# Rescheduling the work around the feed-forward block: slot work issued ahead on Pool and Vector, the coupling affine moved to Scalar, the last half-update deferred

A Trainium2 kernel in raw Bass, reviewed for correctness before it was run.

## The reference

~~~python
import numpy as np
import jax
import jax.numpy as jnp
def _softmax(x, axis=-1):
    return jax.nn.softmax(x, axis=axis)
def _gelu(x):
    return jax.nn.gelu(x, approximate=True)
def _silu(x):
    return jax.nn.silu(x)
def _sigmoid(x):
    return jax.nn.sigmoid(x)
def _layernorm(x, axis=-1, eps=1e-05):
    m = jnp.mean(x, axis=axis, keepdims=True)
    v = jnp.var(x, axis=axis, keepdims=True)
    return (x - m) / jnp.sqrt(v + eps)
def _scatter_add(tgt, idx, src, axis=0):
    return tgt.at[idx].add(src)
def _segment_sum(src, seg, n):
    return jax.ops.segment_sum(src, seg, n)
kernel_name = 'mk_xattn_ffn_d1_seqx_r4_727180'
def setup_inputs(seed: int=0):
    np.random.seed(seed)
    _w = jnp.asarray
    def _rec_inputs():
        import jax
        import jax.numpy as jnp
        _rk = jax.random.key(seed)
        x = 7.22e-05 + 1 * jax.random.normal(jax.random.fold_in(_rk, 1), (64, 256, 256), jnp.float32)
        _lenS = 256 - jax.random.randint(jax.random.fold_in(_rk, 7), (64,), 0, max(1, 256 // 4) + 1, jnp.int32)
        _lenS2 = 120 - jax.random.randint(jax.random.fold_in(_rk, 8), (64,), 0, max(1, 120 // 4) + 1, jnp.int32)
        _ctx_1024P = jax.random.normal(jax.random.fold_in(_rk, 11), (64, 16, 256), jnp.float32)
        _ctx_1024c = jax.random.dirichlet(jax.random.fold_in(_rk, 511), 0.3 * jnp.ones((16,), jnp.float32), (64, 120))
        _ctx_1024t = jnp.einsum('bsk,bkd->bsd', _ctx_1024c, _ctx_1024P)
        _ctx_1024t = _ctx_1024t * jax.lax.rsqrt(jnp.mean(jnp.square(_ctx_1024t)) + 1e-12) * 0.953939
        ctx_1024 = 4.13588e-05 + 0.999923 * (_ctx_1024t + 0.3 * jax.random.normal(jax.random.fold_in(_rk, 611), (64, 120, 256), jnp.float32))
        _validS = jnp.arange(256)[None, :] < _lenS[:, None]
        _validS2 = jnp.arange(120)[None, :] < _lenS2[:, None]
        _causal = jnp.tril(jnp.ones((256, 256), dtype=bool))
        mask_Bx1xS2_bk0 = jnp.logical_not(jnp.broadcast_to(_validS2[:, None, :], (64, 1, 120)))
        return (x, ctx_1024, mask_Bx1xS2_bk0)
    x, ctx_1024, mask_Bx1xS2_bk0 = _rec_inputs()
    def _L0_xattn_setup():
        import jax, jax.numpy as jnp
        import numpy as np
        B, S, E, H = (4, 512, 256, 16)
        DH = E // H
        def _make_heads(v, n_heads):
            b, n, e = v.shape
            return jnp.moveaxis(v.reshape(b, n, n_heads, e // n_heads), -2, 0)
        key = jax.random.key(seed)
        k1, k2, k3, k4, k5 = jax.random.split(key, 5)
        return {'query': jax.random.normal(k1, (B, S, E), dtype=jnp.float32), 'key': jax.random.normal(k2, (B, S, E), dtype=jnp.float32), 'value': jax.random.normal(k3, (B, S, E), dtype=jnp.float32), 'mask': jax.random.randint(k4, (B, 1, S), 0, 2).astype(bool), 'W_out': jax.random.normal(k5, (E, E), dtype=jnp.float32) / np.sqrt(E), 'scale': jnp.asarray(1.0, dtype=jnp.float32), 'log_C': jnp.asarray(np.log(10.0), dtype=jnp.float32)}
    _L0_xattn_all = _L0_xattn_setup()
    _L0_xattn_in = {k: v for k, v in _L0_xattn_all.items() if k in ('W_out', 'scale', 'log_C')}
    del _L0_xattn_all
    def _L0_ffn_setup():
        import jax, jax.numpy as jnp
        import numpy as np
        B, S, DIM = (4, 1024, 256)
        BASE_COUPLING = 0.1
        NUM_CYCLES = 3
        def _gelu(x):
            return jax.nn.gelu(x, approximate=False)
        def _coupling_net(h, w1, b1, w2, b2, w3, b3, w4, b4):
            h = _gelu(h @ w1 + b1)
            h = _gelu(h @ w2 + b2)
            h = _gelu(h @ w3 + b3)
            return jax.nn.sigmoid(h @ w4 + b4)
        def _global_net(h, w1, b1, w2, b2, w3, b3):
            h = _gelu(h @ w1 + b1)
            h = _gelu(h @ w2 + b2)
            return jax.nn.sigmoid(h @ w3 + b3)
        def _twist(x):
            o_r, o_i, p_r, p_i = jnp.split(x, 4, axis=-1)
            return jnp.concatenate([p_r, -p_i, -o_r, o_i], axis=-1)
        key = jax.random.key(seed)
        ks = jax.random.split(key, 9)
        d = DIM
        def w(k, fan_in, fan_out):
            return jax.random.normal(k, (fan_in, fan_out), dtype=jnp.float32) / np.sqrt(fan_in).astype(np.float32)
        inp = {'x': jax.random.normal(ks[0], (B, S, d), dtype=jnp.float32)}
        cn_dims = [(d, d), (d, d // 2), (d // 2, d // 4), (d // 4, 1)]
        for i, (a, b) in enumerate(cn_dims):
            inp[f'cn_w{i + 1}'] = w(ks[1 + i], a, b)
            inp[f'cn_b{i + 1}'] = jnp.zeros((b,), dtype=jnp.float32)
        gc_dims = [(d, d // 2), (d // 2, d // 4), (d // 4, 1)]
        for i, (a, b) in enumerate(gc_dims):
            inp[f'gc_w{i + 1}'] = w(ks[5 + i], a, b)
            inp[f'gc_b{i + 1}'] = jnp.zeros((b,), dtype=jnp.float32)
        inp['adaptive_range'] = jnp.full((1,), 0.2, dtype=jnp.float32)
        return inp
    _L0_ffn_all = _L0_ffn_setup()
    _L0_ffn_in = {k: v for k, v in _L0_ffn_all.items() if k in ('cn_w1', 'cn_b1', 'cn_w2', 'cn_b2', 'cn_w3', 'cn_b3', 'cn_w4', 'cn_b4', 'gc_w1', 'gc_b1', 'gc_w2', 'gc_b2', 'gc_w3', 'gc_b3', 'adaptive_range')}
    del _L0_ffn_all
    return {'x': x, 'ctx_1024': ctx_1024, 'mask_Bx1xS2_bk0': mask_Bx1xS2_bk0, 'L0_xattn_W_out': _L0_xattn_in['W_out'], 'L0_xattn_scale': _L0_xattn_in['scale'], 'L0_xattn_log_C': _L0_xattn_in['log_C'], 'L0_ffn_cn_w1': _L0_ffn_in['cn_w1'], 'L0_ffn_cn_b1': _L0_ffn_in['cn_b1'], 'L0_ffn_cn_w2': _L0_ffn_in['cn_w2'], 'L0_ffn_cn_b2': _L0_ffn_in['cn_b2'], 'L0_ffn_cn_w3': _L0_ffn_in['cn_w3'], 'L0_ffn_cn_b3': _L0_ffn_in['cn_b3'], 'L0_ffn_cn_w4': _L0_ffn_in['cn_w4'], 'L0_ffn_cn_b4': _L0_ffn_in['cn_b4'], 'L0_ffn_gc_w1': _L0_ffn_in['gc_w1'], 'L0_ffn_gc_b1': _L0_ffn_in['gc_b1'], 'L0_ffn_gc_w2': _L0_ffn_in['gc_w2'], 'L0_ffn_gc_b2': _L0_ffn_in['gc_b2'], 'L0_ffn_gc_w3': _L0_ffn_in['gc_w3'], 'L0_ffn_gc_b3': _L0_ffn_in['gc_b3'], 'L0_ffn_adaptive_range': _L0_ffn_in['adaptive_range']}
def reference(x, ctx_1024, mask_Bx1xS2_bk0, L0_xattn_W_out, L0_xattn_scale, L0_xattn_log_C, L0_ffn_cn_w1, L0_ffn_cn_b1, L0_ffn_cn_w2, L0_ffn_cn_b2, L0_ffn_cn_w3, L0_ffn_cn_b3, L0_ffn_cn_w4, L0_ffn_cn_b4, L0_ffn_gc_w1, L0_ffn_gc_b1, L0_ffn_gc_w2, L0_ffn_gc_b2, L0_ffn_gc_w3, L0_ffn_gc_b3, L0_ffn_adaptive_range):
    import jax
    import jax.numpy as jnp
    def _L0_xattn_ref(query, key, value, mask, W_out, scale, log_C):
        import jax, jax.numpy as jnp
        import numpy as np
        B, S, E, H = (4, 512, 256, 16)
        DH = E // H
        def _make_heads(v, n_heads):
            b, n, e = v.shape
            return jnp.moveaxis(v.reshape(b, n, n_heads, e // n_heads), -2, 0)
        q = _make_heads(query, H)
        k = _make_heads(key, H)
        v = _make_heads(value, H)
        d_k = q.shape[-1]
        u = jnp.einsum('hbqd,hbkd->hbqk', q, k) * scale / np.sqrt(d_k)
        logits = jnp.tanh(u) * jnp.exp(log_C)
        logits = jnp.where(mask, -jnp.inf, logits)
        attn = jax.nn.softmax(logits, axis=-1)
        out_heads = jnp.einsum('hbqk,hbkd->hbqd', attn, v)
        out = jnp.moveaxis(out_heads, 0, -2).reshape(query.shape)
        return out @ W_out.T
    def _L0_ffn_ref(x, cn_w1, cn_b1, cn_w2, cn_b2, cn_w3, cn_b3, cn_w4, cn_b4, gc_w1, gc_b1, gc_w2, gc_b2, gc_w3, gc_b3, adaptive_range):
        import jax, jax.numpy as jnp
        import numpy as np
        B, S, DIM = (4, 1024, 256)
        BASE_COUPLING = 0.1
        NUM_CYCLES = 3
        def _gelu(x):
            return jax.nn.gelu(x, approximate=False)
        def _coupling_net(h, w1, b1, w2, b2, w3, b3, w4, b4):
            h = _gelu(h @ w1 + b1)
            h = _gelu(h @ w2 + b2)
            h = _gelu(h @ w3 + b3)
            return jax.nn.sigmoid(h @ w4 + b4)
        def _global_net(h, w1, b1, w2, b2, w3, b3):
            h = _gelu(h @ w1 + b1)
            h = _gelu(h @ w2 + b2)
            return jax.nn.sigmoid(h @ w3 + b3)
        def _twist(x):
            o_r, o_i, p_r, p_i = jnp.split(x, 4, axis=-1)
            return jnp.concatenate([p_r, -p_i, -o_r, o_i], axis=-1)
        global_context = x.mean(axis=1, keepdims=True)
        gf = _global_net(global_context, gc_w1, gc_b1, gc_w2, gc_b2, gc_w3, gc_b3)
        out = x
        for _ in range(NUM_CYCLES):
            tf = _coupling_net(out, cn_w1, cn_b1, cn_w2, cn_b2, cn_w3, cn_b3, cn_w4, cn_b4)
            combined = 0.7 * gf + 0.3 * tf
            coupling = BASE_COUPLING + adaptive_range * (combined - 0.5) * 2.0
            out = out + coupling * _twist(out)
        return out
    x = x + _L0_xattn_ref(_layernorm(x, axis=-1), ctx_1024, ctx_1024, mask_Bx1xS2_bk0, L0_xattn_W_out, L0_xattn_scale, L0_xattn_log_C)
    x = x + _L0_ffn_ref(_layernorm(x, axis=-1), L0_ffn_cn_w1, L0_ffn_cn_b1, L0_ffn_cn_w2, L0_ffn_cn_b2, L0_ffn_cn_w3, L0_ffn_cn_b3, L0_ffn_cn_w4, L0_ffn_cn_b4, L0_ffn_gc_w1, L0_ffn_gc_b1, L0_ffn_gc_w2, L0_ffn_gc_b2, L0_ffn_gc_w3, L0_ffn_gc_b3, L0_ffn_adaptive_range)
    return x
_drawn_inputs = setup_inputs
def setup_inputs(seed=0):
    import zlib
    import numpy as np
    out = dict(_drawn_inputs(seed))
    spreads = {'L0_ffn_cn_b1': (0.0, 2.0),
     'L0_ffn_cn_b2': (0.0, 2.0),
     'L0_ffn_cn_b3': (0.0, 2.0),
     'L0_ffn_gc_b1': (0.0, 0.8),
     'L0_ffn_gc_b2': (0.0, 2.0)}
    factors = {'L0_ffn_cn_w1': 8.0,
     'L0_ffn_cn_w2': 8.0,
     'L0_ffn_cn_w3': 6.771,
     'L0_ffn_cn_w4': 7.833,
     'L0_ffn_gc_w1': 6.431,
     'L0_ffn_gc_w2': 6.558,
     'L0_ffn_gc_w3': 4.946}
    for name, (base, spread) in spreads.items():
        noise = np.random.default_rng([zlib.crc32(name.encode()), seed]).standard_normal(out[name].shape)
        drawn = base * np.exp(spread * noise) if base else spread * noise
        out[name] = jnp.asarray(drawn.astype(out[name].dtype))
    for name, factor in factors.items():
        out[name] = (out[name] * factor).astype(out[name].dtype)
    return out
~~~

## The kernel before

This version passed the check below.

Parts that the change does not touch are left out, as marked.

~~~python
from contextlib import ExitStack
import concourse.bass as bass
from concourse import mybir
ALU = mybir.AluOpType
ACT = mybir.ActivationFunctionType
AX = mybir.AxisListType
F32 = mybir.dt.float32
F16 = mybir.dt.float16
U8 = mybir.dt.uint8
P = 128
EPS = 1e-5
MASKED = -1e30
EXP_ROOM = 64.0
Q_SCALE = 256.0
K_SCALE = 256.0
TINY = 1e-30
class Waits:
    def __init__(self, eng):
        self.eng, self.seen = eng, {}
    def __call__(self, sem, n):
        if n > self.seen.get(sem.name, 0):
            self.eng.wait_ge(sem, n)
            self.seen[sem.name] = n
def xattn_ffn_kernel(nc, x, ctx, mask, W_out, scale, log_C,
                     cn_w1, cn_b1, cn_w2, cn_b2, cn_w3, cn_b3, cn_w4, cn_b4,
                     gc_w1, gc_b1, gc_w2, gc_b2, gc_w3, gc_b3, adaptive_range, out):
    NB, S, E = x.shape
    KEYS = ctx.shape[1]
    H, DH = 16, 16
    TT = S // P
    EK = E // P
    PAIRS = H // 2
    HG = 4
    NG = H // HG
    SLOT = 2 * DH
    M2, M3 = cn_w2.shape[1], cn_w3.shape[1]
    G1, G2 = gc_w1.shape[1], gc_w2.shape[1]
    GROUP = 8
    CB = 4
    CT = CB * S
    HALF = CT // 2
    CYCLES = 3
    NORM_LAG = 3
    LAG = 4
    XR = 16
    NLOAD = 4
    BANK = 512
    NGROUPS = NB // GROUP
    with ExitStack() as stack:
        def sb(name, shape, dt=F32):
            return stack.enter_context(nc.sbuf_tensor(name, shape, dt))
        def sem(name):
            return stack.enter_context(nc.semaphore(name))
# ... lines 54 to 76 left out
        sign_ar = sb("sign_ar", [P, 1])
        cs_tok = sb("cs_tok", [P, 1])
        cs_glob = sb("cs_glob", [P, 1])
        cs_base = sb("cs_base", [P, 1])
        clip = sb("clip", [P, 1])
        shift = sb("shift", [P, 1])
        u_scale = sb("u_scale", [P, 1])
        mask_u8 = sb("mask_u8", [NB, KEYS], U8)
        mask_f = sb("mask_f", [NB, KEYS])
        exp_bias = sb("exp_bias", [KEYS, NB])
        xy = sb("xy", [P, XR, TT * E])
        cbuf = sb("cbuf", [KEYS, NLOAD, E])
# ... lines 89 to 115 left out
        f_hat = sb("f_hat", [P, TT, E])
        f_t = sb("f_t", [P, EK, GROUP * S])
        f_sum = sb("f_sum", [P, EK, GROUP])
        h1 = sb("h1", [P, 2, EK, CT])
        h2 = sb("h2", [P, 2, CT])
        h3 = sb("h3", [P, 2, HALF])
        coup = sb("coup", [P, 2, CT])
        move = sb("move", [P, EK, CT])
        gh1 = sb("gh1", [P, GROUP])
        gh2 = sb("gh2", [P, GROUP])
        gth = sb("gth", [P, GROUP])
        cs_batch = sb("cs_batch", [P, GROUP])
        ps = stack.enter_context(nc.psum_tensor("ps", [P, 8, BANK], F32))
        ps_flat = ps[:].rearrange("p b n -> p (b n)")
        SCORE_BANKS = ((0, 1), (2, 3))
        PV_BANKS = (4, 5)
        TR_BANK = 6
        X_BANK = 7
# ... lines 134 to 177 left out
        s_l3, s_h3 = sem("s_l3"), sem("s_h3")
        s_l4, s_th = sem("s_l4"), sem("s_th")
        s_coup = sem("s_coup")
        s_move = sem("s_move")
        s_upd = sem("s_upd")
        s_glob, s_gact, s_gcs = sem("s_glob"), sem("s_gact"), sem("s_gcs")
        s_back = sem("s_back")
        s_res = sem("s_res")
# ... lines 186 to 203 left out
        ]
        for n, one in enumerate((scale, log_C, cn_b4, gc_b3, adaptive_range)):
            weight_loads.append((scal[:, n:n + 1], one.partition_broadcast(P)))
        n_weights = 16 * len(weight_loads)
        def slots():
            for i in range(-2, NB + LAG + 1):
                yield "attention", i
                done = i - LAG
                if done >= 0 and (done + 1) % GROUP == 0:
                    yield "ffn", done // GROUP
        def passes(g):
            n = g * CYCLES * 2
            for cyc in range(CYCLES):
                yield cyc, n + 2 * cyc, n + 2 * cyc + 1
        @block.sync
        def _(eng):
# ... lines 220 to 232 left out
            def store(b):
                wait(s_res, b + 1)
                eng.dma_start(out[b].rearrange("(p t) e -> p (t e)", t=TT), xy[:, b % XR, :]) \
                   .then_inc(s_st[b % XR], 16)
            late = []
            for kind, i in slots():
                if kind != "attention":
                    late = list(range(i * GROUP, (i + 1) * GROUP))
                    continue
                for b in late[:2]:
                    store(b)
                late = late[2:]
                if i == -2:
                    load(0)
# ... lines 247 to 249 left out
                    load(2)
                elif 0 <= i + 4 < NB and i >= -1:
                    load(i + 4)
            for b in late:
                store(b)
            for n in range(XR):
                eng.wait_ge(s_st[n], 16 * (NB // XR))
        @block.gpsimd
        def _(eng):
# ... lines 259 to 271 left out
            def prepare(b):
# ... lines 273 to 275 left out
                wait(s_rstd, b)
                eng.tensor_scalar(var1[:], mv1[:, b % 2, :, 1], EPS, None, ALU.add).then_inc(s_var, 1)
                wait(s_qhat, 2 * b)
                eng.tensor_scalar(neg_mean1[:], mv1[:, b % 2, :, 0], -1.0, None, ALU.mult).then_inc(s_mean, 1)
                wait(s_var, b + 1)
                eng.tensor_tensor(rstd1[:, b % 2, :], var1[:], minus_half[:], ALU.pow).then_inc(s_rstd, 1)
                wait(s_ldc[b % NLOAD], 16 * (b // NLOAD + 1))
                if b >= 3:
                    wait(s_pv, 2 * (b - 2))
                eng.tensor_scalar(va[:, b % 3, :, 0:DH], cbuf[:, b % NLOAD, :].rearrange("k (h d) -> k h d", d=DH),
                                  1.0, None, ALU.mult).then_inc(s_va, 1)
            def query_hat(b):
                wait(s_rstd, b + 1)
                wait(s_mean, b + 1)
                wait(s_qlo, b)
                for t in range(TT):
                    eng.tensor_scalar(q_hat[:, t, :], xy[:, b % XR, t * E:(t + 1) * E],
                                      neg_mean1[:, t:t + 1], rstd1[:, b % 2, t:t + 1],
                                      ALU.add, ALU.mult).then_inc(s_qhat, 1)
            def key_hat(b):
                wait(s_kinv, b + 1)
                wait(s_klo, b)
                eng.tensor_scalar(k_hat[:], cbuf[:, b % NLOAD, :], k_inv[:, 0:1], K_SCALE, ALU.mult, ALU.mult) \
                   .then_inc(s_khat, 1)
            def norm_2(b):
                wait(s_mv2, 2 * (b + 1))
                wait(s_fhat, 2 * b)
                eng.tensor_scalar(var2[:], mv2[:, :, 1], EPS, None, ALU.add).then_inc(s_var2, 1)
                eng.tensor_scalar(neg_mean2[:], mv2[:, :, 0], -1.0, None, ALU.mult).then_inc(s_mean2, 1)
                wait(s_var2, b + 1)
                eng.tensor_tensor(rstd2[:], var2[:], minus_half[:], ALU.pow).then_inc(s_rstd2, 1)
                wait(s_rstd2, b + 1)
                wait(s_mean2, b + 1)
                wait(s_ftr, b)
                for t in range(TT):
                    eng.tensor_scalar(f_hat[:, t, :], xy[:, b % XR, t * E:(t + 1) * E],
                                      neg_mean2[:, t:t + 1], rstd2[:, t:t + 1], ALU.add, ALU.mult).then_inc(s_fhat, 1)
            for kind, i in slots():
                if kind != "attention":
                    continue
                if 0 <= i - NORM_LAG < NB:
                    norm_2(i - NORM_LAG)
                if i + 2 < NB:
                    prepare(i + 2)
                    query_hat(i + 2)
                    key_hat(i + 2)
        @block.vector
        def _(eng):
            wait = Waits(eng)
            wait(s_pool0, 8)
            eng.tensor_copy(ident16[:], ident[:]).then_inc(s_vec0, 1)
            wait(s_mask, 16)
            eng.tensor_copy(mask_f[:], mask_u8[:]).then_inc(s_vec0, 1)
            def constants():
                wait(s_w, n_weights)
                eng.memset(w4rep[:], 0.0).then_inc(s_vec0, 1)
                eng.tensor_scalar(half_b4[:], scal[:, 2:3], 0.5, None, ALU.mult).then_inc(s_vec0, 1)
                eng.tensor_scalar(half_gb3[:], scal[:, 3:4], 0.5, None, ALU.mult).then_inc(s_vec0, 1)
                eng.tensor_scalar(sign_ar[:], scal[:, 4:5], sign[:, 0:1], None, ALU.mult).then_inc(s_vec0, 1)
                eng.tensor_scalar(cs_base[:], sign[:], 0.1, None, ALU.mult).then_inc(s_vec0, 1)
                eng.tensor_scalar(u_scale[:], scal[:, 0:1], 1.0 / (Q_SCALE * K_SCALE * DH ** 0.5), None, ALU.mult) \
                   .then_inc(s_vec0, 1)
                eng.tensor_scalar(g3rep[0:G2, :], ones[0:G2, :], g3col[0:G2, 0:1], None, ALU.mult).then_inc(s_vec0, 1)
                wait(s_vec0, 9)
                eng.tensor_scalar(w4rep[0:M3, 0, :], ones[0:M3, :], w4col[0:M3, 0:1], None, ALU.mult).then_inc(s_vec0, 1)
                eng.tensor_scalar(w4rep[M3:P, 1, :], ones[M3:P, :], w4col[M3:P, 0:1], None, ALU.mult).then_inc(s_vec0, 1)
                eng.tensor_scalar(cs_tok[:], sign_ar[:], 0.3, None, ALU.mult).then_inc(s_vec0, 1)
                eng.tensor_scalar(cs_glob[:], sign_ar[:], 0.7, None, ALU.mult).then_inc(s_vec0, 1)
                wait(s_act0, 1)
                eng.tensor_scalar(shift[:], clip[:], -EXP_ROOM, 0.0, ALU.add, ALU.max).then_inc(s_vec0, 1)
                wait(s_pe0, 2)
                eng.tensor_copy(wo_t[:].rearrange("p k e -> p (k e)"), banks(X_BANK)).then_inc(s_vec0, 1)
                wait(s_vec0, 15)
                eng.tensor_scalar(exp_bias[:], banks(TR_BANK)[0:KEYS, 0:NB], MASKED, shift[0:KEYS, 0:1],
                                  ALU.mult, ALU.subtract).then_inc(s_vec0, 1)
            def stats(b):
                wait(s_ldx[b % NLOAD], 16 * (b // NLOAD + 1))
                for t in range(TT):
# ... lines 354 to 358 left out
                for t in range(TT):
                    wait(s_stats, 2 * b + t + 1)
                    eng.bn_aggr(mv1[:, b % 2, t, :], stats1[:, t, :]).then_inc(s_mv, 1)
            def key_max(b):
                wait(s_ldc[b % NLOAD], 16 * (b // NLOAD + 1))
                wait(s_kamax, b)
                eng.tensor_reduce(k_max[:], cbuf[:, b % NLOAD, :], AX.X, ALU.max, apply_absolute_value=True) \
                   .then_inc(s_kmax, 1)
            def key_scale(b):
                wait(s_kmax, b + 1)
                wait(s_tsc, b)
                eng.tensor_scalar(k_amax[:], k_max[:], TINY, None, ALU.max).then_inc(s_kamax, 1)
            def key_inverse(b):
                wait(s_kamax, b + 1)
                wait(s_khat, b)
                eng.reciprocal(k_inv[:], k_amax[:]).then_inc(s_kinv, 1)
                if b >= 4:
                    wait(s_tanh, NG * (b - 3))
                eng.tensor_scalar(t_scale[:, b % 4, :], k_amax[:], u_scale[0:KEYS, 0:1], 1.0, ALU.mult, ALU.mult) \
                   .then_inc(s_tsc, 1)
            HEAD = 4 * 2 * DH
            def kz_heads(b, part):
                z = kz[:, b % 2, 0, part, 0, :]
                return bass.AP(z.tensor, z.offset, [list(z.ap[0]), [2 * HEAD, PAIRS], [HEAD + DH, 2], [1, DH]])
            def key_high(b):
                wait(s_khat, b + 1)
                if b >= 2:
                    wait(s_ktr, 2 * (b - 1))
                eng.tensor_copy(kz_heads(b, 0), k_hat[:].rearrange("k (p j d) -> k p j d", j=2, d=DH)) \
                   .then_inc(s_khi, 1)
            def key_low(b):
                wait(s_khi, b + 1)
                eng.tensor_tensor(kz_heads(b, 1), k_hat[:].rearrange("k (p j d) -> k p j d", j=2, d=DH),
                                  kz_heads(b, 0), ALU.subtract).then_inc(s_klo, 1)
            def key_twice(b):
                wait(s_klo, b + 1)
                eng.tensor_copy(kz[:, b % 2, :, :, 1, :], kz[:, b % 2, :, :, 0, :]).then_inc(s_kz, 1)
            q_pairs = q_hat[:].rearrange("p t (a d) -> p (t a) d", d=2 * DH)
            def q_part(b, part):
                return q_hl[:, b % 2].rearrange("p t a r h d -> p (t a) r h d")[:, :, 0, part, :]
            def query_high(b):
                wait(s_qhat, 2 * (b + 1))
                if b >= 2:
                    wait(s_qtr, 2 * (b - 1))
                eng.tensor_scalar(q_part(b, 0), q_pairs, Q_SCALE, None, ALU.mult).then_inc(s_qhi, 1)
            def query_low(b):
                wait(s_qhi, b + 1)
                eng.scalar_tensor_tensor(q_part(b, 1), q_pairs, Q_SCALE, q_part(b, 0),
                                         ALU.mult, ALU.subtract).then_inc(s_qlo, 1)
            def query_twice(b):
                wait(s_qlo, b + 1)
                both = q_hl[:, b % 2].rearrange("p t a r h d -> p (t a) r (h d)")
# ... lines 411 to 422 left out
                                banks(TR_BANK).bitcast(F16)[:, 0:PAIRS * KEYS].rearrange("p (a q) -> p a q", q=KEYS)) \
                   .then_inc(s_kst, 1)
            def divide(b):
                for t in range(TT):
                    heads = banks(PV_BANKS[t]).rearrange("p (h s) -> p h s", s=SLOT)
                    wait(s_otr, 2 * b + t + 1)
                    wait(s_otok, 2 * (b - 1) + t + 1)
                    eng.reciprocal(inv_sum[:, t, :], heads[:, :, DH]).then_inc(s_inv, 1)
                for t in range(TT):
                    heads = banks(PV_BANKS[t]).rearrange("p (h s) -> p h s", s=SLOT)
                    wait(s_inv, 2 * b + t + 1)
                    wait(s_oftr, b)
                    eng.tensor_tensor(o_tok[:, t, :].rearrange("p (h d) -> p h d", d=DH), heads[:, :, 0:DH],
                                      inv_sum[:, t, :].unsqueeze(2).to_broadcast([P, H, DH]), ALU.mult) \
                       .then_inc(s_otok, 1)
            def attn_features(b):
                wait(s_oftr, b + 1)
                wait(s_proj, b)
                eng.tensor_copy(of_t[:].rearrange("p k q -> p (k q)"), banks(X_BANK)).then_inc(s_oft, 1)
            def residual(b):
                wait(s_proj, b + 1)
                eng.tensor_tensor(xy[:, b % XR, :], xy[:, b % XR, :], banks(X_BANK), ALU.add).then_inc(s_y, 1)
            def stats_2(b):
                wait(s_y, b + 1)
                wait(s_mv2, 2 * b)
                for t in range(TT):
                    eng.bn_stats(stats2[:, t, :], xy[:, b % XR, t * E:(t + 1) * E]).then_inc(s_stats2, 1)
                wait(s_rstd2, b)
                wait(s_mean2, b)
                for t in range(TT):
                    wait(s_stats2, 2 * b + t + 1)
                    eng.bn_aggr(mv2[:, t, :], stats2[:, t, :]).then_inc(s_mv2, 1)
            def update(g, chunk, n):
                wait(s_gcs, g + 1)
                for half in range(2):
                    turn = 2 * n + half
                    wait(s_th, turn + 1)
                    for b in range(half * CB // 2, (half + 1) * CB // 2):
                        c = coup[:, chunk, b * S:(b + 1) * S]
                        eng.tensor_scalar(c, c, cs_tok[:, 0:1], cs_batch[:, chunk * CB + b:chunk * CB + b + 1],
                                          ALU.mult, ALU.add).then_inc(s_coup, 1)
                    wait(s_coup, (turn + 1) * CB // 2)
                    if turn >= 2:
                        wait(s_upd, EK * (turn - 1))
                    tok = slice(chunk * CT + half * HALF, chunk * CT + (half + 1) * HALF)
                    here = slice(half * HALF, (half + 1) * HALF)
                    for k in range(EK):
                        eng.tensor_tensor(move[:, k, here], f_t[:, 1 - k, tok], coup[:, chunk, here], ALU.mult) \
                           .then_inc(s_move, 1)
                    for k in range(EK):
                        wait(s_move, EK * (turn + 1))
                        eng.tensor_tensor(f_t[:, k, tok], f_t[:, k, tok], move[:, k, here],
                                          (ALU.add, ALU.subtract)[k]).then_inc(s_upd, 1)
            def results(b):
                wait(s_back, b + 1)
                eng.tensor_tensor(xy[:, b % XR, :], xy[:, b % XR, :], banks(PV_BANKS[b % 2]), ALU.add) \
                   .then_inc(s_res, 1)
            late = []
            for kind, i in slots():
                if kind == "attention":
                    new, nxt, old, last = i + 2, i + 1, i - 2, i - NORM_LAG
                    fresh, ahead, past, normed = new < NB, 0 <= nxt < NB, 0 <= old < NB, 0 <= last < NB
                    if normed:
                        residual(last)
                        stats_2(last)
                    for b in late[:2]:
                        results(b)
                    late = late[2:]
                    if ahead:
                        q_stack(nxt, 0)
                    if past:
                        divide(old)
                    if fresh:
                        stats(new)
                    if i == -2:
                        constants()
                    if ahead:
                        q_stack(nxt, 1)
                    if fresh:
                        key_max(new)
                        key_scale(new)
                        key_inverse(new)
                    if ahead:
                        k_stack(nxt, 0)
                    if past:
                        attn_features(old)
                    if fresh:
                        query_high(new)
                        key_high(new)
                    if ahead:
                        k_stack(nxt, 1)
                    if fresh:
                        query_low(new)
                        key_low(new)
                        query_twice(new)
                        key_twice(new)
                else:
                    for cyc, na, nb in passes(i):
                        if cyc == 0:
                            wait(s_gact, 3 * (i + 1))
                            eng.tensor_scalar(cs_batch[:], gth[:], cs_glob[:, 0:1], cs_base[:, 0:1],
                                              ALU.mult, ALU.add).then_inc(s_gcs, 1)
                            wait(s_gcs, i + 1)
                        update(i, 0, na)
                        update(i, 1, nb)
                    late = list(range(i * GROUP, (i + 1) * GROUP))
            for b in late:
                results(b)
        @block.scalar
        def _(eng):
            wait = Waits(eng)
            wait(s_w, n_weights)
            eng.activation(clip[:], scal[:, 1:2], ACT.Exp).then_inc(s_act0, 1)
            def tanh(b, n):
                wait(s_score, NG * b + n + 1)
                wait(s_tsc, b + 1)
                if b >= 2:
                    wait(s_pv, 2 * (b - 2) + n // 2 + 1)
                first = SCORE_BANKS[n % 2][0]
                eng.activation(probs[:, b % 2, n * HG:(n + 1) * HG, :].rearrange("k h q -> k (h q)"),
                               banks(first, 2)[0:KEYS, :], ACT.Tanh, scale=t_scale[:, b % 4, :]).then_inc(s_tanh, 1)
            def exp(b, n):
                wait(s_tanh, NG * b + 2 * n + 2)
                p = probs[:, b % 2, 2 * n * HG:2 * (n + 1) * HG, :].rearrange("k h q -> k (h q)")
                eng.activation(p, p, ACT.Exp, scale=clip[0:KEYS, 0:1], bias=exp_bias[:, b:b + 1]).then_inc(s_exp, 1)
            def attn_out(b, n):
                wait(s_pv, 2 * b + n + 1)
                if b >= 2:
                    wait(s_otr, 2 * (b - 1))
                eng.activation(o_t[:, b % 2, 2 * n:2 * n + 2, :].rearrange("p c q -> p (c q)"),
                               banks(PV_BANKS[n]), ACT.Copy).then_inc(s_ot, 1)
            def features(b):
                wait(s_ftr, b + 1)
                if b >= GROUP:
                    g = b // GROUP
                    wait(s_back, b - GROUP + 1)
                    wait(s_glob, 3 * g)
                at = b % GROUP
                for k in range(EK):
                    eng.activation(f_t[:, k, at * S:(at + 1) * S], banks(X_BANK)[:, k * S:(k + 1) * S],
                                   ACT.Identity, accum_out=f_sum[:, k, at:at + 1]).then_inc(s_ft, 1)
            def gelu1(n, chunk):
                if n >= 2:
                    wait(s_l2, 2 * (n - 1))
                for m in range(EK):
                    wait(s_l1, 2 * n + m + 1)
                    eng.activation(h1[:, chunk, m, :], banks(SCORE_BANKS[m][0], 2), ACT.Gelu, bias=b1[:, m:m + 1]) \
                       .then_inc(s_h1, 1)
            def gelu2(n, chunk, half):
                wait(s_l2, 2 * n + half + 1)
                if n >= 2:
                    wait(s_l3, n - 1)
                eng.activation(h2[:, chunk, half * HALF:(half + 1) * HALF], banks(PV_BANKS[half]), ACT.Gelu,
                               bias=b2[:, 0:1]).then_inc(s_h2, 1)
            def gelu3(n, chunk):
                wait(s_l3, n + 1)
                if n >= 2:
                    wait(s_l4, 2 * (n - 1))
                eng.activation(h3[:, chunk, :], banks(L3_BANKS[chunk]), ACT.Gelu, bias=b3[:, 0:1]).then_inc(s_h3, 1)
            def token_tanh(n, chunk, half):
                wait(s_l4, 2 * n + half + 1)
                if n >= 2:
                    wait(s_move, EK * (2 * (n - 2) + half + 1))
                eng.activation(coup[:, chunk, half * HALF:(half + 1) * HALF], banks(L4_BANKS[half]), ACT.Tanh,
                               scale=0.5, bias=half_b4[:, 0:1]).then_inc(s_th, 1)
            wait(s_vec0, 16)
            for kind, i in slots():
                if kind == "attention":
                    on, past = 0 <= i < NB, 0 <= i - 1 < NB
                    if on:
                        tanh(i, 0)
                        tanh(i, 1)
                        exp(i, 0)
                    if 0 <= i - LAG < NB:
                        features(i - LAG)
                    if past:
                        attn_out(i - 1, 1)
                    if on:
                        tanh(i, 2)
                        tanh(i, 3)
                        exp(i, 1)
                        attn_out(i, 0)
                else:
                    glob = banks(TR_BANK)
                    for cyc, na, nb in passes(i):
                        gelu1(na, 0)
                        if cyc == 0:
                            wait(s_glob, 3 * i + 1)
                            eng.activation(gh1[:], glob[:, 0:GROUP], ACT.Gelu, bias=gb1[:, 0:1], scale=1.0 / S) \
                               .then_inc(s_gact, 1)
                        gelu1(nb, 1)
                        if cyc == 0:
                            wait(s_glob, 3 * i + 2)
                            eng.activation(gh2[0:G2, :], glob[0:G2, GROUP:2 * GROUP], ACT.Gelu, bias=gb2[0:G2, 0:1]) \
                               .then_inc(s_gact, 1)
                        gelu2(na, 0, 0)
                        gelu2(na, 0, 1)
                        if cyc == 0:
                            wait(s_glob, 3 * i + 3)
                            if i:
                                wait(s_gcs, i)
                            eng.activation(gth[:], glob[:, 2 * GROUP:3 * GROUP], ACT.Tanh, scale=0.5,
                                           bias=half_gb3[:, 0:1]).then_inc(s_gact, 1)
                        gelu2(nb, 1, 0)
                        gelu3(na, 0)
                        gelu2(nb, 1, 1)
                        token_tanh(na, 0, 0)
                        token_tanh(na, 0, 1)
                        gelu3(nb, 1)
                        token_tanh(nb, 1, 0)
                        token_tanh(nb, 1, 1)
        @block.tensor
        def _(eng):
            wait = Waits(eng)
            reader = {}
            def claim(*which):
                for bank in which:
                    if bank in reader:
                        wait(*reader[bank])
            def read_by(s, n, *which):
                for bank in which:
                    reader[bank] = (s, n)
            wait(s_pool0, 4)
            wait(s_w, n_weights)
            for k in range(EK):
                for m in range(EK):
                    last = eng.transpose(banks(X_BANK)[:, k * E + m * P:k * E + (m + 1) * P],
                                         wo_in[:, m, k * P:(k + 1) * P], ident[:])
            last.then_inc(s_pe0, 1)
            wait(s_vec0, 2)
            eng.transpose(banks(TR_BANK)[0:KEYS, 0:NB], mask_f[:], ident[0:NB, 0:NB]).then_inc(s_pe0, 1)
            read_by(s_vec0, 16, X_BANK, TR_BANK)
            def query_stack(b, t):
                wait(s_qhl, b + 1)
                claim(TR_BANK)
                dst = banks(TR_BANK).bitcast(F16)
                for pair in range(PAIRS):
                    last = eng.transpose(dst[:, pair * P:(pair + 1) * P],
                                         q_hl[:, b % 2, t, pair].rearrange("p r h d -> p (r h d)"), ident16[:])
                last.then_inc(s_qtr, 1)
                read_by(s_qst, 2 * b + t + 1, TR_BANK)
            def key_stack(b, n):
                wait(s_kz, b + 1)
# ... lines 666 to 723 left out
            def norm_to_features(b):
# ... lines 725 to 731 left out
                read_by(s_ft, 2 * (b + 1), X_BANK)
            def layer1(g, n, chunk):
                if n < 2 * CYCLES * g + 2:
                    wait(s_ft, 2 * (g * GROUP + (chunk + 1) * CB))
                for m in range(EK):
                    claim(*SCORE_BANKS[m])
                for half in range(2):
                    if n >= 2 * CYCLES * g + 2:
                        wait(s_upd, EK * (2 * (n - 2) + half + 1))
                    tok = chunk * CT + half * HALF
                    for m in range(EK):
                        for k in range(EK):
                            last = eng.matmul(banks(SCORE_BANKS[m][half]), w1[:, k, m * P:(m + 1) * P],
                                              f_t[:, k, tok:tok + HALF], start=(k == 0), stop=(k == EK - 1))
                        if half:
                            last.then_inc(s_l1, 1)
                for m in range(EK):
                    read_by(s_h1, 2 * n + m + 1, *SCORE_BANKS[m])
            def layer2(n, chunk, half):
                wait(s_h1, 2 * (n + 1))
                claim(PV_BANKS[half])
                for k in range(EK):
                    last = eng.matmul(banks(PV_BANKS[half]), w2[:, k, :], h1[:, chunk, k, half * HALF:(half + 1) * HALF],
                                      start=(k == 0), stop=(k == EK - 1))
                last.then_inc(s_l2, 1)
                read_by(s_h2, 2 * n + half + 1, PV_BANKS[half])
            def layer3(n, chunk):
                wait(s_h2, 2 * (n + 1))
                claim(L3_BANKS[chunk])
                for half in range(2):
                    last = eng.matmul(banks(L3_BANKS[chunk])[half * M3:(half + 1) * M3, :], w3[:],
                                      h2[:, chunk, half * HALF:(half + 1) * HALF], start=True, stop=True,
                                      tile_position=(0, half * M3))
                last.then_inc(s_l3, 1)
                read_by(s_h3, n + 1, L3_BANKS[chunk])
            def layer4(n, chunk):
                wait(s_h3, n + 1)
                for half in range(2):
                    claim(L4_BANKS[half])
                    eng.matmul(banks(L4_BANKS[half]), w4rep[:, half, :], h3[:, chunk, :], start=True, stop=True) \
                       .then_inc(s_l4, 1)
                    read_by(s_th, 2 * n + half + 1, L4_BANKS[half])
            def global_net(g, layer):
                dst = banks(TR_BANK)
                if layer == 0:
                    wait(s_ft, 2 * (g + 1) * GROUP)
                    claim(TR_BANK)
                    for k in range(EK):
                        last = eng.matmul(dst[:, 0:GROUP], g1[:, k, :], f_sum[:, k, :], start=(k == 0), stop=(k == EK - 1))
                else:
                    wait(s_gact, 3 * g + layer)
                    if layer == 1:
                        last = eng.matmul(dst[0:G2, GROUP:2 * GROUP], g2[:], gh1[:], start=True, stop=True)
                    else:
                        last = eng.matmul(dst[:, 2 * GROUP:3 * GROUP], g3rep[0:G2, :], gh2[0:G2, :],
                                          start=True, stop=True)
                last.then_inc(s_glob, 1)
                read_by(s_gact, 3 * g + layer + 1, TR_BANK)
            def to_tokens(b, n):
                wait(s_upd, EK * (2 * n + (b % CB) // (CB // 2) + 1))
                bank, at = PV_BANKS[b % 2], b % GROUP
                claim(bank)
                for t in range(TT):
                    for k in range(EK):
                        last = eng.transpose(banks(bank)[:, t * E + k * P:t * E + (k + 1) * P],
                                             f_t[:, k, at * S + t * P:at * S + (t + 1) * P], ident[:])
                last.then_inc(s_back, 1)
                read_by(s_res, b + 1, bank)
            late = []
            for kind, i in slots():
                if kind == "attention":
                    nxt, done, old = i + 1, i - 1, i - 2
                    on, ahead, past, older = 0 <= i < NB, 0 <= nxt < NB, 0 <= done < NB, 0 <= old < NB
                    if on:
                        scores(i, 0)
                        scores(i, 1)
                    for b, n in late[:2]:
                        to_tokens(b, n)
                    late = late[2:]
                    if ahead:
                        query_stack(nxt, 0)
                    if 0 <= i - LAG < NB:
                        norm_to_features(i - LAG)
                    if older:
                        attn_to_tokens(old)
                    if ahead:
                        query_stack(nxt, 1)
                    if past:
                        weighted_values(done, 1)
                    if on:
                        scores(i, 2)
                        scores(i, 3)
                    if ahead:
                        key_stack(nxt, 0)
                    if older:
                        attn_to_features(old)
                    if on:
                        weighted_values(i, 0)
                    if ahead:
                        key_stack(nxt, 1)
                    if older:
                        project(old)
                else:
                    for cyc, na, nb in passes(i):
                        layer1(i, na, 0)
                        if cyc == 0:
                            global_net(i, 0)
                        layer1(i, nb, 1)
                        if cyc == 0:
                            global_net(i, 1)
                        layer2(na, 0, 0)
                        layer2(na, 0, 1)
                        if cyc == 0:
                            global_net(i, 2)
                        layer2(nb, 1, 0)
                        layer3(na, 0)
                        layer2(nb, 1, 1)
                        layer4(na, 0)
                        layer3(nb, 1)
                        layer4(nb, 1)
                    first = i * GROUP
                    late = [(first + k, na if k < CB else nb) for k in range(GROUP)]
            for b, n in late:
                to_tokens(b, n)
_INS = ['x', 'ctx_1024', 'mask_Bx1xS2_bk0', 'L0_xattn_W_out', 'L0_xattn_scale', 'L0_xattn_log_C',
# ... lines 857 to 859 left out
def kernel(**inputs):
# ... lines 861 to 866 left out
    for name in _INS:
# ... lines 868 to 870 left out
        args.append(nc.dram_tensor(f"in_{name}_dram", a.shape, _mybir.dt.from_np(a.dtype), kind="ExternalInput").ap())
    shape = tuple(inputs['x'].shape)
    args.append(nc.dram_tensor("out_0_dram", shape, _mybir.dt.float32, kind="ExternalOutput").ap())
# ... lines 874 to 877 left out
~~~

## The change

The change fills the Vector and Pool engines while Tensor and Scalar run the feed-forward network of a group. The second norm and the fresh query and key work of the attention slot that follows the block are issued at the head of the block. The affine that turns the tanh into the coupling moves from Vector to Scalar as an Identity activation with per-partition scale and bias. The last half-chunk update of each group is deferred into the next attention slot.

~~~diff
--- before.py
+++ after.py
@@ -309,10 +309,13 @@
                 wait(s_ftr, b)
                 for t in range(TT):
                     eng.tensor_scalar(f_hat[:, t, :], xy[:, b % XR, t * E:(t + 1) * E],
                                       neg_mean2[:, t:t + 1], rstd2[:, t:t + 1], ALU.add, ALU.mult).then_inc(s_fhat, 1)
+            early = None
             for kind, i in slots():
-                if kind != "attention":
+                if kind == "ffn":
+                    i = early = i * GROUP + GROUP + LAG
+                elif i == early:
                     continue
                 if 0 <= i - NORM_LAG < NB:
                     norm_2(i - NORM_LAG)
                 if i + 2 < NB:
@@ -451,41 +454,36 @@
                 wait(s_mean2, b)
                 for t in range(TT):
                     wait(s_stats2, 2 * b + t + 1)
                     eng.bn_aggr(mv2[:, t, :], stats2[:, t, :]).then_inc(s_mv2, 1)
-            def update(g, chunk, n):
-                wait(s_gcs, g + 1)
-                for half in range(2):
-                    turn = 2 * n + half
-                    wait(s_th, turn + 1)
-                    for b in range(half * CB // 2, (half + 1) * CB // 2):
-                        c = coup[:, chunk, b * S:(b + 1) * S]
-                        eng.tensor_scalar(c, c, cs_tok[:, 0:1], cs_batch[:, chunk * CB + b:chunk * CB + b + 1],
-                                          ALU.mult, ALU.add).then_inc(s_coup, 1)
-                    wait(s_coup, (turn + 1) * CB // 2)
-                    if turn >= 2:
-                        wait(s_upd, EK * (turn - 1))
-                    tok = slice(chunk * CT + half * HALF, chunk * CT + (half + 1) * HALF)
-                    here = slice(half * HALF, (half + 1) * HALF)
-                    for k in range(EK):
-                        eng.tensor_tensor(move[:, k, here], f_t[:, 1 - k, tok], coup[:, chunk, here], ALU.mult) \
-                           .then_inc(s_move, 1)
-                    for k in range(EK):
-                        wait(s_move, EK * (turn + 1))
-                        eng.tensor_tensor(f_t[:, k, tok], f_t[:, k, tok], move[:, k, here],
-                                          (ALU.add, ALU.subtract)[k]).then_inc(s_upd, 1)
+            def update(n, chunk, half):
+                turn = 2 * n + half
+                wait(s_coup, (turn + 1) * CB // 2)
+                if turn >= 2:
+                    wait(s_upd, EK * (turn - 1))
+                tok = slice(chunk * CT + half * HALF, chunk * CT + (half + 1) * HALF)
+                here = slice(half * HALF, (half + 1) * HALF)
+                for k in range(EK):
+                    eng.tensor_tensor(move[:, k, here], f_t[:, 1 - k, tok], coup[:, chunk, here], ALU.mult) \
+                       .then_inc(s_move, 1)
+                for k in range(EK):
+                    wait(s_move, EK * (turn + 1))
+                    eng.tensor_tensor(f_t[:, k, tok], f_t[:, k, tok], move[:, k, here],
+                                      (ALU.add, ALU.subtract)[k]).then_inc(s_upd, 1)
             def results(b):
                 wait(s_back, b + 1)
                 eng.tensor_tensor(xy[:, b % XR, :], xy[:, b % XR, :], banks(PV_BANKS[b % 2]), ALU.add) \
                    .then_inc(s_res, 1)
-            late = []
+            def second_norm(b):
+                residual(b)
+                stats_2(b)
+            late, rest, early = [], None, None
             for kind, i in slots():
                 if kind == "attention":
                     new, nxt, old, last = i + 2, i + 1, i - 2, i - NORM_LAG
-                    fresh, ahead, past, normed = new < NB, 0 <= nxt < NB, 0 <= old < NB, 0 <= last < NB
-                    if normed:
-                        residual(last)
-                        stats_2(last)
+                    fresh, ahead, past = new < NB and i != early, 0 <= nxt < NB, 0 <= old < NB
+                    if 0 <= last < NB and i != early:
+                        second_norm(last)
                     for b in late[:2]:
                         results(b)
                     late = late[2:]
                     if ahead:
@@ -497,8 +495,11 @@
                     if i == -2:
                         constants()
                     if ahead:
                         q_stack(nxt, 1)
+                    if rest is not None:
+                        update(rest, 1, 1)
+                        rest = None
                     if fresh:
                         key_max(new)
                         key_scale(new)
                         key_inverse(new)
@@ -516,16 +517,36 @@
                         key_low(new)
                         query_twice(new)
                         key_twice(new)
                 else:
+                    early = i * GROUP + GROUP + LAG
+                    new = early + 2
+                    if early - NORM_LAG < NB:
+                        second_norm(early - NORM_LAG)
+                    if new < NB:
+                        stats(new)
+                        key_max(new)
+                        key_scale(new)
+                        key_inverse(new)
+                        query_high(new)
+                        key_high(new)
+                        query_low(new)
+                        key_low(new)
+                        query_twice(new)
+                        key_twice(new)
                     for cyc, na, nb in passes(i):
                         if cyc == 0:
                             wait(s_gact, 3 * (i + 1))
+                            if i:
+                                wait(s_coup, i * CYCLES * GROUP)
                             eng.tensor_scalar(cs_batch[:], gth[:], cs_glob[:, 0:1], cs_base[:, 0:1],
                                               ALU.mult, ALU.add).then_inc(s_gcs, 1)
-                            wait(s_gcs, i + 1)
-                        update(i, 0, na)
-                        update(i, 1, nb)
+                        update(na, 0, 0)
+                        update(na, 0, 1)
+                        update(nb, 1, 0)
+                        if cyc < CYCLES - 1:
+                            update(nb, 1, 1)
+                    rest = nb
                     late = list(range(i * GROUP, (i + 1) * GROUP))
             for b in late:
                 results(b)
         @block.scalar
@@ -578,14 +599,20 @@
                 wait(s_l3, n + 1)
                 if n >= 2:
                     wait(s_l4, 2 * (n - 1))
                 eng.activation(h3[:, chunk, :], banks(L3_BANKS[chunk]), ACT.Gelu, bias=b3[:, 0:1]).then_inc(s_h3, 1)
-            def token_tanh(n, chunk, half):
+            def coupling(g, n, chunk, half):
                 wait(s_l4, 2 * n + half + 1)
                 if n >= 2:
                     wait(s_move, EK * (2 * (n - 2) + half + 1))
                 eng.activation(coup[:, chunk, half * HALF:(half + 1) * HALF], banks(L4_BANKS[half]), ACT.Tanh,
                                scale=0.5, bias=half_b4[:, 0:1]).then_inc(s_th, 1)
+                wait(s_gcs, g + 1)
+                wait(s_th, 2 * n + half + 1)
+                for b in range(half * CB // 2, (half + 1) * CB // 2):
+                    c = coup[:, chunk, b * S:(b + 1) * S]
+                    eng.activation(c, c, ACT.Identity, scale=cs_tok[:, 0:1],
+                                   bias=cs_batch[:, chunk * CB + b:chunk * CB + b + 1]).then_inc(s_coup, 1)
             wait(s_vec0, 16)
             for kind, i in slots():
                 if kind == "attention":
                     on, past = 0 <= i < NB, 0 <= i - 1 < NB
@@ -625,13 +652,13 @@
                                            bias=half_gb3[:, 0:1]).then_inc(s_gact, 1)
                         gelu2(nb, 1, 0)
                         gelu3(na, 0)
                         gelu2(nb, 1, 1)
-                        token_tanh(na, 0, 0)
-                        token_tanh(na, 0, 1)
+                        coupling(i, na, 0, 0)
+                        coupling(i, na, 0, 1)
                         gelu3(nb, 1)
-                        token_tanh(nb, 1, 0)
-                        token_tanh(nb, 1, 1)
+                        coupling(i, nb, 1, 0)
+                        coupling(i, nb, 1, 1)
         @block.tensor
         def _(eng):
             wait = Waits(eng)
             reader = {}
~~~

## The check

The check is the build for the chip, then a run in the instruction-level simulator with its race detector on. The run must end, and the outputs must be finite and agree with the reference within bounds. The ways it can end:

A. it passes
B. a data race: two accesses to the same memory (SBUF, PSUM or DRAM) that nothing orders, a PSUM bank conflict among them
C. a semaphore race: a wait that different increments can meet, or an increment or clear that is not ordered with a wait and can change what the wait sees
D. deadlock or hang: instructions wait on each other for ever, whether the build finds the cycle, the simulator stops, or the run times out
E. NaN or inf turns up in an output or on the way
F. wrong values: finite, but they differ from the reference by more than the check allows
G. a read of memory that was never written or still holds another tile's data, or an access out of bounds
H. the build refuses the kernel: no space, an operand or instruction that the hardware rules do not allow, or a check of the builder such as low-precision accumulation
I. the chip stops the program with an error

## The review, before the run

**Slot bookkeeping.** `slots()` yields ffn g right after attention slot 8g+11, so `early = i * GROUP + GROUP + LAG` = 8g+12 is the next attention slot. The last group gives 68, which exists, so the final deferred `update(rest, 1, 1)` still runs. Pool's instruction order does not change, because it had nothing in the ffn slot before. Vector's order does change: second norm 8g+9 and fresh batch 8g+14 now come before every update of group g.

**Least trusted place: Vector's hoisted work against Pool's order.** Take g = 0, so `early` = 12.
- Vector runs `second_norm(9)`. It needs `s_proj` 10, which `project(9)` gives in Tensor slot 11, so it proceeds.
- `stats(14)`, `key_max(14)`, `key_scale(14)` and `key_inverse(14)` show only waits that earlier slots or Vector's own preceding steps meet. Examples are `s_khat` 14 from `key_hat(13)` and `s_tanh` 44 from `tanh(10)`.
- `query_high(14)` then waits `s_qhat` >= 30. After `query_hat(13)` the count is 28, so Pool must run `query_hat(14)`.
- Pool's ffn slot begins with `norm_2(9)`, ahead of `prepare(14)` and `query_hat(14)`. `f_hat` is a single buffer, so `norm_2` has `wait(s_ftr, b)`, here 9.
- `s_ftr` counts Tensor's `norm_to_features`, as `wait(s_ftr, b + 1)` in `features(b)` shows. Slot 11 runs `norm_to_features(7)`, which leaves it at 8. `norm_to_features(8)` runs in Tensor's attention slot 12, after the whole of ffn 0.
- Tensor cannot leave ffn 0. In cycle 1, `layer1` waits `s_upd` >= 2, and only Vector's `update` raises `s_upd`. Those updates sit after the blocked `query_high(14)`.
- Scalar stops too. `coupling` waits `s_gcs` >= 1, and Vector's `cs_batch` instruction, which raises it, is also behind `query_high(14)`.

The cycle is Vector (`s_qhat` 30) → Pool (`s_ftr` 9) → Tensor (`s_upd` 2) → Vector. Scalar hangs off it on `s_gcs`. No wait in the cycle has another source of increments. The earlier version was safe because Vector finished all updates first, so Tensor reached slot 12, ran `norm_to_features(8)` and released Pool.

**Checked and found sound**
- `s_coup`: 2 per half, 4 halves per cycle and 3 cycles give 24 per group. That matches `i * CYCLES * GROUP` before `cs_batch` is overwritten and `(turn + 1) * CB // 2` in `update`.
- `coup`: the tanh, then the in-place affine after `wait(s_th, ...)`, then Vector's read after `s_coup`. Reuse is guarded by the `s_move` wait.
- `cs_batch`: Scalar waits `s_gcs` g+1 before reading it. `gth` is guarded by `wait(s_gcs, i)`.
- `move`: `wait(s_upd, EK * (turn - 1))` still precedes each rewrite, and turns stay in order with the deferred one.
- Deferred update: it covers batches 6 and 7 of the group. `to_tokens` for them waits for the matching `s_upd`. `features` waits `s_back` before overwriting `f_t`.
- X_BANK: `residual(9)` runs after `s_proj` 10, and the shown X_BANK waits follow bank readers.
- The arithmetic of the coupling is unchanged: scale times tanh plus bias, from [P, 1] operands.
- Shapes and operand placement raise no build question. Scale and bias pointer operands are already used by `exp`.

Before ffn 0 every engine's program is the old one, so nothing new should fail earlier.

A: 3%. B: 2%. C: 0.5%. D: 92%. E: 0.5%. F: 1%. G: 0.5%. H: 0.4%. I: 0.1%.

Forecast: D.

## The result

The version deadlocked.

~~~text
DeadlockException: Deadlock detected!
simulate(): machine quiescent with 22 timeline(s) still parked — deadlock:
  core 0 I-11072: parked on SemWait { wait: SyncWait { sync_type: semaphore, id: 177, ant_name: Some("s_h3"), wait_mode: sem_ge_imm, wait_value: Some(2), wait_reg: None }, receive_overhead_ns: 12 }
  core 0 I-143: parked on SemWait { wait: SyncWait { sync_type: semaphore, id: 187, ant_name: Some("s_res"), wait_mode: sem_ge_imm, wait_value: Some(1), wait_reg: None }, receive_overhead_ns: 0 }
  core 0 I-3193: parked on SemWait { wait: SyncWait { sync_type: semaphore, id: 138, ant_name: Some("s_qhat"), wait_mode: sem_ge_imm, wait_value: Some(30), wait_reg: None }, receive_overhead_ns: 7 }
  core 0 I-3195: parked on DeviceAcquire { device: Engine { engine: DVE, component: WAIT_STAGE }, role: OTHER, parts: DeviceParts { mask: 65535, mode: 0 } }
  core 0 I-3197: parked on DeviceAcquire { device: Engine { engine: DVE, component: WAIT_STAGE }, role: OTHER, parts: DeviceParts { mask: 65535, mode: 0 } }
  core 0 I-3199: parked on DeviceAcquire { device: Engine { engine: DVE, component: WAIT_STAGE }, role: OTHER, parts: DeviceParts { mask: 65535, mode: 0 } }
  core 0 I-3201: parked on DeviceAcquire { device: Engine { engine: DVE, component: WAIT_STAGE }, role: OTHER, parts: DeviceParts { mask: 65535, mode: 0 } }
  core 0 I-3203: parked on DeviceAcquire { device: Engine { engine: DVE, component: WAIT_STAGE }, role: OTHER, parts: DeviceParts { mask: 65535, mode: 0 } }
  core 0 I-3205: parked on DeviceAcquire { device: Engine { engine: DVE, component: WAIT_STAGE }, role: OTHER, parts: DeviceParts { mask: 65535, mode: 0 } }
  core 0 I-3207: parked on DeviceAcquire { device: Engine { engine: DVE, component: WAIT_STAGE }, role: OTHER, parts: DeviceParts { mask: 65535, mode: 0 } }
  core 0 I-3208: parked on DeviceAcquire { device: Engine { engine: DVE, component: WAIT_STAGE }, role: OTHER, parts: DeviceParts { mask: 65535, mode: 0 } }
  core 0 I-3214: parked on DeviceAcquire { device: Engine { engine: DVE, component: ISSUE_QUEUE }, role: OTHER, parts: DeviceParts { mask: 65535, mode: 0 } }
  core 0 I-7560: parked on SemWait { wait: SyncWait { sync_type: semaphore, id: 185, ant_name: Some("s_gcs"), wait_mode: sem_ge_imm, wait_value: Some(1), wait_reg: None }, receive_overhead_ns: 4 }
  core 0 I-928: parked on SemWait { wait: SyncWait { sync_type: semaphore, id: 170, ant_name: Some("s_ftr"), wait_mode: sem_ge_imm, wait_value: Some(9), wait_reg: None }, receive_overhead_ns: 35 }
  core 0 I-929:
~~~

## The repair

A later version passed the same check. Against the failing version:

~~~diff
--- before.py
+++ after.py
@@ -273,18 +273,19 @@
                 wait(s_mv, 2 * (b + 1))
                 if b >= 2:
                     wait(s_qhat, 2 * (b - 1))
                 wait(s_rstd, b)
                 eng.tensor_scalar(var1[:], mv1[:, b % 2, :, 1], EPS, None, ALU.add).then_inc(s_var, 1)
                 wait(s_qhat, 2 * b)
                 eng.tensor_scalar(neg_mean1[:], mv1[:, b % 2, :, 0], -1.0, None, ALU.mult).then_inc(s_mean, 1)
                 wait(s_var, b + 1)
                 eng.tensor_tensor(rstd1[:, b % 2, :], var1[:], minus_half[:], ALU.pow).then_inc(s_rstd, 1)
+            def values(b):
                 wait(s_ldc[b % NLOAD], 16 * (b // NLOAD + 1))
                 if b >= 3:
                     wait(s_pv, 2 * (b - 2))
                 eng.tensor_scalar(va[:, b % 3, :, 0:DH], cbuf[:, b % NLOAD, :].rearrange("k (h d) -> k h d", d=DH),
                                   1.0, None, ALU.mult).then_inc(s_va, 1)
             def query_hat(b):
                 wait(s_rstd, b + 1)
                 wait(s_mean, b + 1)
                 wait(s_qlo, b)
@@ -308,26 +309,31 @@
                 wait(s_mean2, b + 1)
                 wait(s_ftr, b)
                 for t in range(TT):
                     eng.tensor_scalar(f_hat[:, t, :], xy[:, b % XR, t * E:(t + 1) * E],
                                       neg_mean2[:, t:t + 1], rstd2[:, t:t + 1], ALU.add, ALU.mult).then_inc(s_fhat, 1)
             early = None
             for kind, i in slots():
                 if kind == "ffn":
                     i = early = i * GROUP + GROUP + LAG
-                elif i == early:
+                    if i + 2 < NB:
+                        prepare(i + 2)
+                        query_hat(i + 2)
+                        key_hat(i + 2)
                     continue
                 if 0 <= i - NORM_LAG < NB:
                     norm_2(i - NORM_LAG)
-                if i + 2 < NB:
+                if i + 2 < NB and i != early:
                     prepare(i + 2)
                     query_hat(i + 2)
                     key_hat(i + 2)
+                if i + 2 < NB:
+                    values(i + 2)
         @block.vector
         def _(eng):
             wait = Waits(eng)
             wait(s_pool0, 8)
             eng.tensor_copy(ident16[:], ident[:]).then_inc(s_vec0, 1)
             wait(s_mask, 16)
             eng.tensor_copy(mask_f[:], mask_u8[:]).then_inc(s_vec0, 1)
             def constants():
                 wait(s_w, n_weights)
~~~

## Which parts matter

Each of these was run through the same check:

- only the part of the repair at lines 282 to 282 (from `wait(s_ldc[b % NLOAD], 16 * (b // NLOAD + 1))`) of the failing version: deadlocked, as before
- only the part of the repair at lines 317 to 317 (from `elif i == early:`) of the failing version: deadlocked, as before
- only the part of the repair at lines 321 to 321 (from `if i + 2 < NB:`) of the failing version: deadlocked, as before
- the repair without its part at lines 317 to 317 (from `elif i == early:`) of the failing version: deadlocked, as before
- the repair without its part at lines 321 to 321 (from `if i + 2 < NB:`) of the failing version: failed with a data race ("RaceCondition: Single-core race (core 0) / READ(var1) without proper synchronization with prior op WRITE(var1) which is Pool instruction #168, but this READ is only synchronized with Pool instructions through #165. / Prior Instruction I-944 :  PL TensorScalarPtr out=[dt.float32@var1_set:[[2, 128], [1, 2]]] in=[dt.float32@mv1_set+1:[[8, 128], [2, 2]], 0.00001] op0=AluOpType.add reverse0=False op1=AluOpType.bypass reverse1=False apply_transpose=False is_tensor_scalar_addr=False is_scalar_tensor_tensor=False is_tensor_tensor_scan=False negate_second_output=")
- the repair without its part at lines 325 to 325 (from `@block.vector`) of the failing version: deadlocked, as before

## Why

**Code order first**, for group 0. There GROUP is 8 and LAG is 4, so ffn 0 follows attention slot 11 and `early` is 12.

- Vector, in its ffn branch: `second_norm(9)`, then `stats(14)`, `key_max(14)`, `key_scale(14)`, `key_inverse(14)` and `query_high(14)`. The `cs_batch` instruction that raises `s_gcs`, and every `update`, come after these.
- Pool, in its next trip: `norm_2(9)`, then `prepare(14)`, then `query_hat(14)`.
- Scalar, in cycle 0: `gelu3(na, 0)`, then `coupling(i, na, 0, 0)`, and only later `gelu3(nb, 1)`.
- Tensor: the whole of ffn 0, with `layer4(nb, 1)` closing cycle 0. `norm_to_features(8)` and `weighted_values(11, 1)` belong to attention slot 12, after the block.

**Who waits.** Each wait matches a line of the dump.

1. `query_high(14)` waits `s_qhat` >= 30. Pool's `query_hat(13)` left it at 28.
2. Pool is still in `norm_2(9)`, at `wait(s_ftr, b)`, which needs 9. Slot 11's `norm_to_features(7)` left 8.
3. Tensor cannot reach slot 12. It is parked on `s_h3` >= 2 in `layer4(1, 1)`.
4. Scalar owes that increment from `gelu3(1, 1)`. It is parked before it, on `s_gcs` >= 1 in `coupling`.
5. `s_gcs` comes from Vector, behind `query_high(14)`. The circle closes.

The `s_res` >= 1 entry is Sync's `store(0)`, which is a bystander. The DVE entries on WAIT_STAGE and ISSUE_QUEUE are not semaphore waits; they fit instructions queued behind the parked one.

**A second cycle lies behind the first.** `prepare(14)` ends with the `va` copy, which waits `s_pv` >= 24. By `wait(s_pv, 2 * b + n + 1)` in `attn_out`, 24 is `weighted_values(11, 1)`, again a slot 12 step. It also stands in front of `query_hat(14)`.

**The repair** leaves Vector's new order alone and changes Pool.
- The part at line 317 issues only `prepare`, `query_hat` and `key_hat` for batch 14 in the ffn trip. `norm_2(9)` goes back to slot 12.
- The part at line 282 cuts the `va` copy out of `prepare` into `values`. The part at line 325 calls it in the attention slot.
- The part at line 321 stops slot 12 from preparing batch 14 a second time.

This is a cure. By the printed waits, what Pool now runs ahead of the block needs only work of slot 11 or before, Pool's own earlier steps and the steps that Vector issues before `query_high(14)`.

**What the runs show.** With only the part at 317, `norm_2(9)` is out of the way and the kernel still deadlocked. That fits the `s_pv` wait. Without the part at 317 it deadlocked, but that variant also never issues `query_hat(14)`, so it does not isolate `norm_2`. With only the part at 321, `norm_2(9)` is still in front, and `query_hat(14)` is never issued either. Without the part at 321 the kernel got past the deadlock and failed with a race on `var1`: the second `prepare(14)` finds `wait(s_var, b + 1)` already met. Without the part at 325, and with only the part at 282, `values` is never called and nothing in the printed code raises `s_va`.

**Not at fault.** The deferred last `update` is unchanged by the repair. So is the move of the coupling affine to Scalar. That move puts Scalar into the printed circle; with the old `token_tanh`, Tensor would instead stop at `layer1`'s `s_upd` >= 2 (not run).

**Not settled.** The tool text of the deadlocked partial runs is not printed, so their parked waits are inferred. The repair without its part at 282 was not run.

## On a chip

It would hang on a chip too: the circle consists of the kernel's own semaphore waits in fixed engine order, and no wait in it has another source of increments. The Trainium skill, "Debugging Trainium Hangs", lists an unsatisfiable set of semaphore waits as a usual cause of a hang, seen as an execution timeout. No chip run is shown.

## The review in hindsight

The forecast and the core were right. The deciding step was to follow `query_high(14)` to `s_qhat` 30, then Pool's `norm_2(9)` to `s_ftr` 9, and to place `norm_to_features(8)` in Tensor's slot 12. The dump prints those two waits.

Two flaws remain. "Tensor (s_upd 2)" and "Scalar hangs off it on `s_gcs`" put the circle one step too late. Scalar's `gelu3(nb, 1)` follows `coupling(i, na, 0, 0)`, so Tensor stops already at `layer4`'s `s_h3` 2, and Scalar is a link of the circle. Reading Scalar's cycle 0 in order would have shown it.

The review also stopped at the first blocked wait. `prepare(14)` holds `wait(s_pv, 2 * (b - 2))`, which needs 24 and therefore `weighted_values(11, 1)` in slot 12. A fix that moved only `norm_2(9)` would have kept the hang, as the run with only the part at line 317 indicates.

## What to carry to other kernels

When one engine's work is moved ahead of a block, check what every producer it waits on must run first in its own order. Any wait there that is met only by work after the block closes a circle if the block cannot finish without later work of the moved engine, even if the producer's own order did not change. After finding one such wait, read on: a second one may stand in front of the same increment, as `s_pv` did behind `s_ftr`. When work moves to an earlier trip, make sure the old trip no longer issues it; in the run without the part at line 321 the duplicate found its wait already met and raced on `var1`.
